# A change to a kernel

A Trainium2 kernel in Tile for eight cores. Each change is traced through the code before it is run; then its result is given, and at the end why.

## The inputs

From the reference program:

~~~python
kernel_name = 'mk_flamingo_gated_d1_seqx_r4_a2100c'
~~~

The reference program's inputs, by name, type and shape, before any split over the cores:

~~~text
x: bfloat16 [32, 128, 512]
ctx_512: bfloat16 [32, 128, 128]
g_xattn: bfloat16 [1]
g_ffn: bfloat16 [1]
L0_ffn_Wr: bfloat16 [512, 7]
L0_ffn_br: bfloat16 [7]
L0_ffn_gate_bias: bfloat16 [7]
L0_ffn_Wup: bfloat16 [7, 512, 512]
L0_ffn_bup: bfloat16 [7, 512]
L0_ffn_Wgate: bfloat16 [7, 512, 512]
L0_ffn_bgate: bfloat16 [7, 512]
L0_ffn_Wdown: bfloat16 [7, 512, 512]
L0_ffn_bdown: bfloat16 [7, 512]
L0_ffn_Wsu: bfloat16 [512, 512]
L0_ffn_bsu: bfloat16 [512]
L0_ffn_Wsg: bfloat16 [512, 512]
L0_ffn_bsg: bfloat16 [512]
L0_ffn_Wsd: bfloat16 [512, 512]
L0_ffn_bsd: bfloat16 [512]
~~~

## The kernel

This version passes the check below. Lines that stand in the diff are not repeated here, as marked.

~~~python
# ... lines 1 to 11 stand in the diff
NB = 4
E = 7
# ... lines 14 to 19 stand in the diff
    t = pool.tile([128, n], F32, name=f"rs_t{tag}")
    nc.vector.tensor_scalar(out=v[:], in0=var, scalar1=1e-5, scalar2=None, op0=ALU.add)
    nc.vector.tensor_scalar(
        out=y[:].bitcast(I32), in0=v[:].bitcast(I32), scalar1=1, scalar2=None, op0=ALU.logical_shift_right
    )
    nc.vector.tensor_scalar(
        out=y[:].bitcast(I32), in0=y[:].bitcast(I32), scalar1=-1.0, scalar2=float(0x5F3759DF), op0=ALU.mult, op1=ALU.add
# ... lines 27 to 69 stand in the diff
            nc.sync.dma_start(out=t[:], in_=ap.rearrange("(k p) n -> p k n", p=128))
            W[key] = t
# ... lines 72 to 285 stand in the diff
                if rank:
                    phys = logical_to_physical_core_id(base, arm.node_id_4)
# ... lines 288 to 302 stand in the diff
~~~

## The check

Each version is built for the chip and then run in the instruction-level simulator with its race detector on. The run must end, and the outputs must be finite and agree with the reference within bounds. A version can fail by a data race, a semaphore race, a deadlock, NaN or inf, wrong values, a read of memory that it has not written, or a refusal by the build. The simulator fills memory that was never written with NaN and refuses most reads of bytes that still belong to an earlier tile. Tile gives a tile its slot at its first write; tiles of one tag take their slots in the order in which the code first writes them, while other ready work may be reordered; a deadlock over slots is found when the kernel is built.

## Change 1, to the kernel above

~~~diff
--- before.py
+++ after.py
@@ -1,11 +1,14 @@
+from contextlib import ExitStack
 import concourse.bass as bass
 import concourse.tile as tile
-from concourse import mybir
+from concourse import dve_ops, mybir
 from concourse.libnrt import PhysicalAddress, logical_to_physical_core_id
 from concourse.replica_groups import get_dma_mask_from_physical
 F32 = mybir.dt.float32
 BF16 = mybir.dt.bfloat16
 I32 = mybir.dt.int32
+U32 = mybir.dt.uint32
+U16 = mybir.dt.uint16
 ACTF = mybir.ActivationFunctionType
 ALU = mybir.AluOpType
 AX = mybir.AxisListType
@@ -14,6 +17,7 @@
 def input_shard_spec():
     ax = ("core_a", "core_b", "hbm")
     return {"x": (ax, None, None), "ctx_512": (ax, None, None)}
+KLIM = 200.0
 def rsqrt(nc, pool, var, n, tag):
     v = pool.tile([128, n], F32, name=f"rs_v{tag}")
     y = pool.tile([128, n], F32, name=f"rs_y{tag}")
@@ -27,43 +31,41 @@
     )
     for _ in range(3):
         nc.vector.tensor_tensor(out=t[:], in0=y[:], in1=y[:], op=ALU.mult)
-        nc.vector.tensor_tensor(out=t[:], in0=t[:], in1=v[:], op=ALU.mult)
-        nc.vector.tensor_scalar(out=t[:], in0=t[:], scalar1=-0.5, scalar2=1.5, op0=ALU.mult, op1=ALU.add)
-        nc.vector.tensor_tensor(out=y[:], in0=y[:], in1=t[:], op=ALU.mult)
+        nc.vector.scalar_tensor_tensor(out=t[:], in0=t[:], scalar=-0.5, in1=v[:], op0=ALU.mult, op1=ALU.mult)
+        nc.vector.scalar_tensor_tensor(out=y[:], in0=t[:], scalar=1.5, in1=y[:], op0=ALU.add, op1=ALU.mult)
     return y
 def kernel(tc: tile.TileContext, ins: dict, outs: list) -> None:
     nc = tc.nc
     x, ctx = ins["x"], ins["ctx_512"]
     out = outs[0]
-    from contextlib import ExitStack
     with ExitStack() as st:
         const = st.enter_context(tc.tile_pool(name="const", bufs=1))
         wpool = st.enter_context(tc.tile_pool(name="w", bufs=1))
+        small = st.enter_context(tc.tile_pool(name="small", bufs=2))
+        psp = st.enter_context(tc.tile_pool(name="psp", bufs=1, space=bass.MemoryType.PSUM))
         work = st.enter_context(tc.tile_pool(name="work", bufs=2))
-        xs, cs = [], []
+        def pt(shape, dt, name):
+            return psp.tile(shape, dt, name=name, tag="pt", bufs=2)
+        def pbig(shape, name):
+            return psp.tile(shape, F32, name=name, tag="big", bufs=2)
+        def pacc(name):
+            return psp.tile([128, 2, 512], F32, name=name, tag="acc", bufs=1)
+        call = const.tile([128, NB, 128], BF16, name="call")
+        nc.sync.dma_start(out=call[:], in_=ctx[:, :, :].rearrange("b t d -> t b d"))
+        xs = []
         for b in range(NB):
             xt = const.tile([128, 512], BF16, name=f"x{b}")
-            nc.sync.dma_start(out=xt[:], in_=x[b])
+            (nc.scalar if b % 2 == 0 else nc.sync).dma_start(out=xt[:], in_=x[b])
             xs.append(xt)
-            ct = const.tile([128, 128], BF16, name=f"c{b}")
-            nc.scalar.dma_start(out=ct[:], in_=ctx[b])
-            cs.append(ct)
+        wr = const.tile([128, 4, 8], BF16, name="wr")
+        nc.gpsimd.memset(wr[:], 0.0)
+        nc.scalar.dma_start(out=wr[:, :, 0:E], in_=ins["L0_ffn_Wr"][:, :].rearrange("(k p) e -> p k e", p=128))
         gts = const.tile([128, 2], BF16, name="gts")
-        nc.scalar.dma_start(out=gts[:, 0:1], in_=ins["g_xattn"][:].partition_broadcast(128))
-        nc.scalar.dma_start(out=gts[:, 1:2], in_=ins["g_ffn"][:].partition_broadcast(128))
-        rb = const.tile([128, 2, E], BF16, name="rb")
-        nc.scalar.dma_start(out=rb[:, 0, :], in_=ins["L0_ffn_br"][:].partition_broadcast(128))
-        nc.scalar.dma_start(out=rb[:, 1, :], in_=ins["L0_ffn_gate_bias"][:].partition_broadcast(128))
-        wr = const.tile([128, 4, E], BF16, name="wr")
-        nc.scalar.dma_start(out=wr[:], in_=ins["L0_ffn_Wr"][:, :].rearrange("(k p) e -> p k e", p=128))
-        bst = const.tile([64, 128], BF16, name="bst")
-        nc.scalar.dma_start(out=bst[0:28, :], in_=ins["L0_ffn_bup"][:, :].rearrange("e (k p) -> (e k) p", p=128))
-        nc.scalar.dma_start(out=bst[28:32, :], in_=ins["L0_ffn_bsu"][:].rearrange("(k p) -> k p", p=128))
-        nc.scalar.dma_start(out=bst[32:60, :], in_=ins["L0_ffn_bgate"][:, :].rearrange("e (k p) -> (e k) p", p=128))
-        nc.scalar.dma_start(out=bst[60:64, :], in_=ins["L0_ffn_bsg"][:].rearrange("(k p) -> k p", p=128))
-        bdn = const.tile([8, 512], BF16, name="bdn")
-        nc.scalar.dma_start(out=bdn[0:7, :], in_=ins["L0_ffn_bdown"][:, :])
-        nc.scalar.dma_start(out=bdn[7:8, :], in_=ins["L0_ffn_bsd"][:].rearrange("(o h) -> o h", o=1))
+        nc.gpsimd.dma_start(out=gts[:, 0:1], in_=ins["g_xattn"][:].partition_broadcast(128))
+        nc.gpsimd.dma_start(out=gts[:, 1:2], in_=ins["g_ffn"][:].partition_broadcast(128))
+        rbb = const.tile([128, 2, E], BF16, name="rbb")
+        nc.gpsimd.dma_start(out=rbb[:, 0, :], in_=ins["L0_ffn_br"][:].partition_broadcast(128))
+        nc.gpsimd.dma_start(out=rbb[:, 1, :], in_=ins["L0_ffn_gate_bias"][:].partition_broadcast(128))
         W = {}
         def load_w(key, ap):
             t = wpool.tile([128, 4, 512], BF16, name=f"w_{key[0]}_{key[1]}")
@@ -72,214 +74,379 @@
         load_w(("u", 7), ins["L0_ffn_Wsu"][:, :])
         load_w(("g", 7), ins["L0_ffn_Wsg"][:, :])
         load_w(("d", 7), ins["L0_ffn_Wsd"][:, :])
+        bst = const.tile([64, 128], BF16, name="bst")
+        nc.gpsimd.dma_start(out=bst[0:28, :], in_=ins["L0_ffn_bup"][:, :].rearrange("e (k p) -> (e k) p", p=128))
+        nc.gpsimd.dma_start(out=bst[28:32, :], in_=ins["L0_ffn_bsu"][:].rearrange("(k p) -> k p", p=128))
+        nc.gpsimd.dma_start(out=bst[32:60, :], in_=ins["L0_ffn_bgate"][:, :].rearrange("e (k p) -> (e k) p", p=128))
+        nc.gpsimd.dma_start(out=bst[60:64, :], in_=ins["L0_ffn_bsg"][:].rearrange("(k p) -> k p", p=128))
+        bdn = const.tile([16, 512], BF16, name="bdn")
+        nc.gpsimd.memset(bdn[:], 0.0)
+        nc.gpsimd.dma_start(out=bdn[0:7, :], in_=ins["L0_ffn_bdown"][:, :])
+        nc.gpsimd.dma_start(out=bdn[7:8, :], in_=ins["L0_ffn_bsd"][:].rearrange("(o h) -> o h", o=1))
         for e in range(E):
             load_w(("u", e), ins["L0_ffn_Wup"][e])
             load_w(("g", e), ins["L0_ffn_Wgate"][e])
             load_w(("d", e), ins["L0_ffn_Wdown"][e])
+        def iota(shape, pattern, cm, name, dt=F32, base=0):
+            t = const.tile(shape, dt, name=name)
+            nc.gpsimd.iota(t[:], pattern=pattern, base=base, channel_multiplier=cm, allow_small_or_imprecise_dtypes=True)
+            return t
+        onesb = const.tile([128, 256], BF16, name="onesb")
+        nc.vector.memset(onesb[:], 1.0)
+        ident = const.tile([128, 128], BF16, name="ident")
+        nc.gpsimd.affine_select(
+            out=ident[:], in_=onesb[:, 0:128], pattern=[[-1, 128]], compare_op=ALU.is_equal, fill=0.0, base=0,
+            channel_multiplier=1)
         xnp, cp, vvs = [], [], []
-        for i in range(2):
-            t = const.tile([128, 2, 4, 4, 32], BF16, name=f"xnp{i}")
-            nc.gpsimd.memset(t[:], 0.0)
+        for b in range(NB):
+            t = const.tile([128, 8, 32], BF16, name=f"cp{b}")
+            nc.gpsimd.memset(t[:], 1.0)
+            nc.gpsimd.tensor_copy(t[:, :, 0:16], call[:, b, :].rearrange("p (k d) -> p k d", d=16))
+            cp.append(t)
+            t = const.tile([128, 8, 17], BF16, name=f"vv{b}")
+            nc.gpsimd.memset(t[:], 1.0)
+            nc.gpsimd.tensor_copy(t[:, :, 0:16], call[:, b, :].rearrange("p (k d) -> p k d", d=16))
+            vvs.append(t)
+            t = const.tile([128, 2, 4, 4, 32], BF16, name=f"xnp{b}")
+            nc.vector.memset(t[:], 0.0)
             xnp.append(t)
-            t = const.tile([128, 8, 32], BF16, name=f"cp{i}")
-            nc.gpsimd.memset(t[:], 0.0)
-            cp.append(t)
-            t = const.tile([128, 8, 17], BF16, name=f"vv{i}")
-            nc.gpsimd.memset(t[:], 1.0)
-            vvs.append(t)
-        idf = const.tile([128, 128], F32, name="idf")
-        ident = const.tile([128, 128], BF16, name="ident")
-        nc.gpsimd.memset(idf[:], 1.0)
+        ksq = const.tile([128, NB * 128], F32, name="ksq")
+        cflat = call[:].rearrange("p b d -> p (b d)")
+        nc.gpsimd.tensor_tensor(out=ksq[:], in0=cflat, in1=cflat, op=ALU.mult)
+        kn = const.tile([128, 32], F32, name="kn")
+        nc.vector.tensor_reduce(out=kn[:], in_=ksq[:].rearrange("p (k d) -> p k d", d=16), axis=AX.X, op=ALU.add)
+        kok = const.tile([128, 32], BF16, name="kok")
+        nc.vector.tensor_scalar(out=kok[:], in0=kn[:], scalar1=KLIM, scalar2=None, op0=ALU.is_le)
+        pf = pt([128, 32], F32, "pf")
+        nc.tensor.matmul(pf[:], lhsT=onesb[:, 0:128], rhs=kok[:], start=True, stop=True)
+        kmin = const.tile([128, 1], F32, name="kmin")
+        nc.vector.tensor_reduce(out=kmin[:], in_=pf[:], axis=AX.X, op=ALU.min)
+        kflag = const.tile([128, 1], I32, name="kflag")
+        nc.vector.tensor_scalar(out=kflag[:], in0=kmin[:], scalar1=127.5, scalar2=None, op0=ALU.is_lt)
+        ub = const.tile([128, 128], BF16, name="ub")
         nc.gpsimd.affine_select(
-            out=idf[:], in_=idf[:], pattern=[[-1, 128]], compare_op=ALU.is_equal, fill=0.0, base=0, channel_multiplier=1
-        )
-        nc.vector.tensor_copy(ident[:], idf[:])
+            out=ub[:], in_=onesb[:, 0:128], pattern=[[1, 128]], compare_op=ALU.is_gt, fill=0.0, base=0,
+            channel_multiplier=-1)
+        nc.vector.scalar_tensor_tensor(
+            out=ub[:], in0=ident[:], scalar=-1024.0, in1=ub[:], op0=ALU.mult, op1=ALU.add)
+        iota8 = iota([128, 8], [[1, 8]], 0, "iota8")
+        iota256 = iota([128, 256], [[1, 256]], 0, "iota256")
+        slot = iota([128, 2], [[128, 2]], 1, "slot")
+        sel = const.tile([16, E, 128], BF16, name="sel")
+        nc.gpsimd.memset(sel[:], 1.0)
+        nc.gpsimd.affine_select(
+            out=sel[:], in_=sel[:], pattern=[[-1, E], [0, 128]], compare_op=ALU.is_equal, fill=0.0, base=-8,
+            channel_multiplier=1)
+        rb = const.tile([128, 2, 8], F32, name="rb")
+        nc.vector.memset(rb[:], -1.0e30)
+        nc.vector.tensor_copy(rb[:, :, 0:E], rbb[:])
         tg = const.tile([128, 2], F32, name="tg")
         nc.scalar.activation(tg[:], gts[:], ACTF.Tanh)
-        nc.vector.tensor_scalar(out=tg[:, 1:2], in0=tg[:, 1:2], scalar1=0.5, scalar2=None, op0=ALU.mult)
-        bdn2 = const.tile([8, 512], BF16, name="bdn2")
-        nc.vector.tensor_scalar(out=bdn2[:], in0=bdn[:], scalar1=2.0, scalar2=None, op0=ALU.mult)
-        iota8 = const.tile([128, 8], F32, name="iota8")
-        nc.gpsimd.iota(iota8[:], pattern=[[1, 8]], base=0, channel_multiplier=0, allow_small_or_imprecise_dtypes=True)
         bT = const.tile([128, 64], F32, name="bT")
-        bTh = const.tile([128, 64], F32, name="bTh")
-        x1 = [const.tile([128, 512], F32, name=f"x1_{b}") for b in range(NB)]
-        xn2T = const.tile([128, 4, NB, 128], BF16, name="xn2T")
-        wts = [const.tile([128, 8], F32, name=f"wts{b}") for b in range(NB)]
-        wtT = const.tile([8, NB, 128], BF16, name="wtT")
-        with ExitStack() as ps1:
-            ps_s = ps1.enter_context(tc.tile_pool(name="ps_s", bufs=2, space=bass.MemoryType.PSUM))
-            ps_t = ps1.enter_context(tc.tile_pool(name="ps_t", bufs=2, space=bass.MemoryType.PSUM))
-            ps_o = ps1.enter_context(tc.tile_pool(name="ps_o", bufs=1, space=bass.MemoryType.PSUM))
-            pb = ps_t.tile([128, 64], BF16, name="pb", tag="pt")
-            nc.tensor.transpose(pb[:], bst[:], ident[0:64, 0:64])
-            nc.vector.tensor_copy(bT[:], pb[:])
-            nc.vector.tensor_scalar(out=bTh[:], in0=pb[:], scalar1=0.5, scalar2=None, op0=ALU.mult)
-            mv = const.tile([128, NB, 2], F32, name="mv")
+        pb = pt([128, 64], BF16, "pb")
+        nc.tensor.transpose(pb[:], bst[:], ident[0:64, 0:64])
+        nc.vector.tensor_copy(bT[:], pb[:])
+        ggs = []
+        for i in range(3):
+            t = const.tile([128, 4, 256], BF16, name=f"gg{i}")
+            nc.gpsimd.memset(t[:], 0.0)
+            ggs.append(t)
+        x1s = [const.tile([128, 2, 512], F32, name=f"x1_{g}") for g in range(2)]
+        xns = [const.tile([128, 2, 512], BF16, name=f"xn_{g}") for g in range(2)]
+        xTs = [const.tile([128, 4, 256], BF16, name=f"xT{g}") for g in range(2)]
+        posm = [const.tile([128, 2, 8], F32, name=f"posm{g}") for g in range(2)]
+        wpb = [const.tile([128, 2, 16], BF16, name=f"wpb{g}") for g in range(2)]
+        wpT = [const.tile([16, 2, 128], BF16, name=f"wpT{g}") for g in range(2)]
+        cnts = [const.tile([128, 2, 8], I32, name=f"cnt{g}") for g in range(2)]
+        mv = const.tile([128, NB, 2], F32, name="mv")
+        for b in range(NB):
+            bs = small.tile([128, 6], F32, name="bs")
+            nc.vector.bn_stats(bs[:], xs[b][:])
+            nc.vector.bn_aggr(mv[:, b, :], bs[:])
+        rstd = rsqrt(nc, const, mv[:, :, 1], NB, "a")
+        for b in range(NB):
+            for s in range(2):
+                nc.vector.tensor_scalar(
+                    out=xnp[b][:, s, :, :, 0:16].rearrange("p g k d -> p k g d"),
+                    in0=xs[b][:, s * 256 : s * 256 + 256].rearrange("p (k g d) -> p k g d", g=4, d=16),
+                    scalar1=mv[:, b, 0:1], scalar2=rstd[:, b : b + 1], op0=ALU.subtract, op1=ALU.mult,
+                )
+        def qk_transposes(b):
+            kT = work.tile([128, 2, 128], BF16, name="kT")
+            qT = work.tile([128, 2, 4, 128], BF16, name="qT")
+            pk = pt([128, 2, 128], BF16, "pk")
+            for s in range(2):
+                nc.tensor.transpose(pk[:, s, :], cp[b][:, s * 4 : s * 4 + 4, :].rearrange("p k d -> p (k d)"), ident[:])
+            nc.vector.tensor_copy(kT[:], pk[:])
+            pq = pt([128, 2, 4, 128], BF16, "pq")
+            for s in range(2):
+                for g in range(4):
+                    nc.tensor.transpose(pq[:, s, g, :], xnp[b][:, s, g].rearrange("p k d -> p (k d)"), ident[:])
+            nc.vector.tensor_copy(qT[:], pq[:])
+            return kT, qT
+        flag = nc.values_load(kflag[0:1, 0:1], min_val=0, max_val=1)
+        with tc.If(flag > 0):
             for b in range(NB):
-                bs = work.tile([128, 6], F32, name="bs")
-                nc.vector.bn_stats(bs[:], xs[b][:])
-                nc.vector.bn_aggr(mv[:, b, :], bs[:])
-            rstd = rsqrt(nc, const, mv[:, :, 1], NB, "a")
-            for b in range(NB):
-                xn, cx, vv = xnp[b % 2], cp[b % 2], vvs[b % 2]
+                kT, qT = qk_transposes(b)
                 for s in range(2):
-                    nc.vector.tensor_scalar(
-                        out=xn[:, s, :, :, 0:16].rearrange("p g k d -> p k g d"),
-                        in0=xs[b][:, s * 256 : s * 256 + 256].rearrange("p (k g d) -> p k g d", g=4, d=16),
-                        scalar1=mv[:, b, 0:1], scalar2=rstd[:, b : b + 1], op0=ALU.subtract, op1=ALU.mult,
-                    )
-                nc.gpsimd.tensor_copy(cx[:, :, 0:16], cs[b][:].rearrange("p (k d) -> p k d", d=16))
-                nc.gpsimd.tensor_copy(vv[:, :, 0:16], cs[b][:].rearrange("p (k d) -> p k d", d=16))
-                kT = work.tile([128, 2, 128], BF16, name="kT")
-                qT = work.tile([128, 2, 4, 128], BF16, name="qT")
-                pk = ps_t.tile([128, 2, 128], BF16, name="pk", tag="pt")
-                for s in range(2):
-                    nc.tensor.transpose(pk[:, s, :], cx[:, s * 4 : s * 4 + 4, :].rearrange("p k d -> p (k d)"), ident[:])
-                nc.vector.tensor_copy(kT[:], pk[:])
-                pq = ps_t.tile([128, 2, 4, 128], BF16, name="pq", tag="pt")
-                for s in range(2):
-                    for g in range(4):
-                        nc.tensor.transpose(pq[:, s, g, :], xn[:, s, g].rearrange("p k d -> p (k d)"), ident[:])
-                    nc.vector.tensor_copy(qT[:, s], pq[:, s])
-                P = work.tile([128, 8, 4, 128], BF16, name="P")
-                for s in range(2):
-                    for jp in range(2):
-                        sc = ps_s.tile([128, 2, 512], F32, name="sc")
-                        for jj in range(2):
-                            j = jp * 2 + jj
-                            nc.tensor.matmul(
-                                sc[:, jj, :], lhsT=kT[32 * j : 32 * j + 16, s, :],
-                                rhs=qT[32 * j : 32 * j + 16, s].rearrange("p g t -> p (g t)"), start=True, stop=True,
-                            )
-                        k0 = s * 4 + jp * 2
-                        nc.scalar.activation(
-                            P[:, k0 : k0 + 2].rearrange("p a g t -> p a (g t)"), sc[:], ACTF.Exp, scale=0.25
-                        )
-                ao = work.tile([128, 512], F32, name="ao")
-                rec = work.tile([128, 32], F32, name="rec")
-                for hf in range(2):
-                    po = ps_o.tile([128, 16, 17], F32, name="po")
-                    for kk in range(4):
+                    mneg = small.tile([128, 4, 4], F32, name="mneg")
+                    for j in range(4):
+                        ps = pt([128, 4, 128], F32, "ps")
                         for g in range(4):
                             nc.tensor.matmul(
-                                po[:, kk * 4 + g, :], lhsT=P[:, hf * 4 + kk, g, :], rhs=vv[:, hf * 4 + kk, :],
-                                start=True, stop=True,
-                            )
-                    r = rec[:, hf * 16 : hf * 16 + 16]
-                    nc.vector.reciprocal(r, po[:, :, 16])
-                    nc.vector.tensor_scalar(out=r, in0=r, scalar1=tg[:, 0:1], scalar2=None, op0=ALU.mult)
-                    nc.vector.tensor_tensor(
-                        out=ao[:, hf * 256 : hf * 256 + 256].rearrange("p (h d) -> p h d", d=16),
-                        in0=po[:, :, 0:16], in1=r.unsqueeze(2).to_broadcast([128, 16, 16]), op=ALU.mult,
+                                ps[:, g, :], lhsT=qT[32 * j : 32 * j + 16, s, g, :], rhs=kT[32 * j : 32 * j + 16, s, :],
+                                start=True, stop=True)
+                        nc.vector.tensor_reduce(out=mneg[:, :, j], in_=ps[:], axis=AX.X, op=ALU.max)
+                    nc.vector.tensor_scalar(
+                        out=xnp[b][:, s, :, :, 16], in0=mneg[:], scalar1=-1.0, scalar2=None, op0=ALU.mult)
+        def attention(b):
+            kT, qT = qk_transposes(b)
+            P = work.tile([128, 8, 512], BF16, name="P")
+            for s in range(2):
+                for jp in range(2):
+                    sc = pbig([128, 2, 512], "sc")
+                    for jj in range(2):
+                        j = jp * 2 + jj
+                        nc.tensor.matmul(
+                            sc[:, jj, :], lhsT=kT[32 * j : 32 * j + 17, s, :],
+                            rhs=qT[32 * j : 32 * j + 17, s].rearrange("p g t -> p (g t)"), start=True, stop=True,
+                        )
+                    k0 = s * 4 + jp * 2
+                    nc.scalar.activation(P[:, k0 : k0 + 2, :], sc[:], ACTF.Exp, scale=0.25)
+            pa = pacc("po")
+            po = pa[:, :, 0:272].rearrange("p f (h d) -> p f h d", d=17)
+            for k in range(8):
+                for g in range(4):
+                    nc.tensor.matmul(
+                        po[:, k // 4, (k % 4) * 4 + g, :], lhsT=P[:, k, g * 128 : (g + 1) * 128],
+                        rhs=vvs[b][:, k, :], start=True, stop=True,
                     )
-                nc.vector.tensor_tensor(out=x1[b][:], in0=ao[:], in1=xs[b][:], op=ALU.add)
-                bs2 = work.tile([128, 6], F32, name="bs2")
-                mv2 = work.tile([128, 2], F32, name="mv2")
-                nc.vector.bn_stats(bs2[:], x1[b][:])
-                nc.vector.bn_aggr(mv2[:], bs2[:])
-                rs2 = rsqrt(nc, work, mv2[:, 1:2], 1, "b")
-                xn2 = work.tile([128, 512], BF16, name="xn2")
+            rec = small.tile([128, 2, 16], F32, name="rec")
+            nc.vector.reciprocal(rec[:], po[:, :, :, 16])
+            nc.vector.tensor_scalar(out=rec[:], in0=rec[:], scalar1=tg[:, 0:1], scalar2=None, op0=ALU.mult)
+            ao = work.tile([128, 512], F32, name="ao")
+            nc.vector.tensor_tensor(
+                out=ao[:].rearrange("p (f h d) -> p f h d", f=2, d=16),
+                in0=po[:, :, :, 0:16], in1=rec[:].unsqueeze(3).to_broadcast([128, 2, 16, 16]), op=ALU.mult,
+            )
+            nc.gpsimd.tensor_tensor(out=x1s[b // 2][:, b % 2, :], in0=ao[:], in1=xs[b][:], op=ALU.add)
+        def ln2_router(g):
+            x1, xT = x1s[g], xTs[g]
+            mv2 = small.tile([128, 2, 2], F32, name="mv2")
+            for t in range(2):
+                bs2 = small.tile([128, 6], F32, name="bs2")
+                nc.vector.bn_stats(bs2[:], x1[:, t, :])
+                nc.vector.bn_aggr(mv2[:, t, :], bs2[:])
+            rs2 = rsqrt(nc, small, mv2[:, :, 1], 2, "b")
+            pg = pt([128, 2, 8], F32, "pg")
+            for t in range(2):
+                xn2 = xns[g][:, t, :]
                 nc.vector.tensor_scalar(
-                    out=xn2[:], in0=x1[b][:], scalar1=mv2[:, 0:1], scalar2=rs2[:],
+                    out=xn2, in0=x1[:, t, :], scalar1=mv2[:, t, 0:1], scalar2=rs2[:, t : t + 1],
                     op0=ALU.subtract, op1=ALU.mult,
                 )
-                px = ps_t.tile([128, 4, 128], BF16, name="px", tag="pt")
+                px = pt([128, 4, 128], BF16, "px")
                 for k in range(4):
                     nc.tensor.transpose(px[:, k, :], xn2[:, k * 128 : (k + 1) * 128], ident[:])
-                nc.vector.tensor_copy(xn2T[:, :, b, :], px[:])
-                pg = ps_t.tile([128, E], F32, name="pg", tag="pt")
+                nc.vector.tensor_copy(xT[:, :, t * 128 : (t + 1) * 128], px[:])
+            for t in range(2):
                 for k in range(4):
-                    nc.tensor.matmul(pg[:], lhsT=xn2T[:, k, b, :], rhs=wr[:, k, :], start=(k == 0), stop=(k == 3))
-                gate = work.tile([128, 8], F32, name="gate")
-                bg = work.tile([128, 8], F32, name="bg")
-                nc.vector.memset(gate[:, 7:8], -3.0e38)
-                nc.vector.memset(bg[:, 7:8], -3.0e38)
-                nc.vector.tensor_tensor(out=gate[:, 0:7], in0=pg[:], in1=rb[:, 0, :], op=ALU.add)
-                nc.vector.tensor_tensor(out=bg[:, 0:7], in0=gate[:, 0:7], in1=rb[:, 1, :], op=ALU.add)
-                mx = work.tile([128, 8], F32, name="mx")
-                mi = work.tile([128, 8], mybir.dt.uint32, name="mi")
-                nc.vector.max_with_indices(mx[:], mi[:], bg[:])
-                mif = work.tile([128, 2], F32, name="mif")
-                nc.vector.tensor_copy(mif[:], mi[:, 0:2])
-                oh = work.tile([128, 2, 8], F32, name="oh")
-                gs = work.tile([128, 2], F32, name="gs")
-                junk = work.tile([128, 2, 8], F32, name="junk")
-                for i in range(2):
-                    nc.vector.tensor_scalar(
-                        out=oh[:, i, :], in0=iota8[:], scalar1=mif[:, i : i + 1], scalar2=None, op0=ALU.is_equal
+                    nc.tensor.matmul(
+                        pg[:, t, :], lhsT=xT[:, k, t * 128 : (t + 1) * 128], rhs=wr[:, k, :],
+                        start=(k == 0), stop=(k == 3),
                     )
-                    nc.vector.tensor_tensor(out=junk[:, i, :], in0=oh[:, i, :], in1=gate[:], op=ALU.mult)
-                nc.vector.tensor_reduce(out=gs[:], in_=junk[:], axis=AX.X, op=ALU.add)
-                d = work.tile([128, 2], F32, name="d")
+            gate = small.tile([128, 2, 8], F32, name="gate")
+            bg = small.tile([128, 2, 8], F32, name="bg")
+            nc.vector.tensor_tensor(
+                out=gate[:], in0=pg[:], in1=rb[:, 0:1, :].to_broadcast([128, 2, 8]), op=ALU.add)
+            nc.vector.tensor_tensor(
+                out=bg[:], in0=gate[:], in1=rb[:, 1:2, :].to_broadcast([128, 2, 8]), op=ALU.add)
+            mx = small.tile([128, 2, 8], F32, name="mx")
+            mi = small.tile([128, 2, 8], U32, name="mi")
+            for t in range(2):
+                nc.vector.max_with_indices(mx[:, t, :], mi[:, t, :], bg[:, t, :])
+            mif = small.tile([128, 2, 2], F32, name="mif")
+            nc.vector.tensor_copy(mif[:], mi[:, :, 0:2])
+            oh = small.tile([128, 2, 2, 8], F32, name="oh")
+            nc.vector.tensor_tensor(
+                out=oh[:].rearrange("p t i e -> p (t i) e"), in0=iota8[:].unsqueeze(1).to_broadcast([128, 4, 8]),
+                in1=mif[:].rearrange("p t i -> p (t i)").unsqueeze(2).to_broadcast([128, 4, 8]), op=ALU.is_equal,
+            )
+            M = small.tile([128, 2, 8], BF16, name="M")
+            nc.vector.tensor_tensor(out=M[:], in0=oh[:, :, 0, :], in1=oh[:, :, 1, :], op=ALU.add)
+            pp = pt([128, 3, 8], F32, "pp")
+            nc.tensor.matmul(pp[:, 2, :], lhsT=onesb[:, 0:128], rhs=M[:, 0, :], start=True, stop=False)
+            nc.tensor.matmul(pp[:, 2, :], lhsT=onesb[:, 0:128], rhs=M[:, 1, :], start=False, stop=True)
+            nc.tensor.matmul(pp[:, 0, :], lhsT=ub[:], rhs=M[:, 0, :], start=True, stop=True)
+            nc.tensor.matmul(pp[:, 1, :], lhsT=ub[:], rhs=M[:, 1, :], start=True, stop=False)
+            nc.tensor.matmul(pp[:, 1, :], lhsT=onesb[:, 0:128], rhs=M[:, 0, :], start=False, stop=True)
+            big = small.tile([128, 8], F32, name="bigc")
+            nc.vector.tensor_scalar(out=cnts[g][:, 0, :], in0=pp[:, 2, :], scalar1=1.0, scalar2=None, op0=ALU.max)
+            nc.vector.tensor_scalar(
+                out=big[:], in0=pp[:, 2, :], scalar1=128.5, scalar2=511.0, op0=ALU.is_gt, op1=ALU.mult)
+            nc.vector.tensor_scalar(out=cnts[g][:, 1, :], in0=big[:], scalar1=1.0, scalar2=None, op0=ALU.add)
+            nc.vector.tensor_scalar(out=posm[g][:], in0=pp[:, 0:2, :], scalar1=1024.0, scalar2=None, op0=ALU.add)
+            nc.vector.tensor_copy(wpb[g][:, :, 8:16], posm[g][:])
+            Mh = small.tile([128, 2, 8], F32, name="Mh")
+            nc.vector.tensor_scalar(out=Mh[:], in0=M[:], scalar1=0.5, scalar2=None, op0=ALU.mult)
+            mg = small.tile([128, 2, 8], F32, name="mg")
+            nc.vector.tensor_tensor(out=mg[:], in0=Mh[:], in1=gate[:], op=ALU.mult)
+            gs = small.tile([128, 2], F32, name="gs")
+            nc.vector.tensor_reduce(out=gs[:], in_=mg[:], axis=AX.X, op=ALU.add)
+            z = small.tile([128, 2, 8], F32, name="z")
+            nc.vector.tensor_tensor(
+                out=z[:], in0=gate[:], in1=gs[:].unsqueeze(2).to_broadcast([128, 2, 8]), op=ALU.subtract)
+            nc.scalar.activation(z[:], z[:], ACTF.Tanh)
+            nc.vector.scalar_tensor_tensor(
+                out=wpb[g][:, :, 0:8], in0=z[:], scalar=1.0, in1=Mh[:], op0=ALU.add, op1=ALU.mult)
+            nc.vector.memset(wpb[g][:, :, 7:8], 1.0)
+            pw = pt([16, 2, 128], BF16, "pw")
+            for t in range(2):
+                nc.tensor.transpose(pw[:, t, :], wpb[g][:, t, :], ident[:])
+            nc.vector.tensor_copy(wpT[g][:], pw[:])
+        regs = {}
+        def load_regs(g):
+            for e in range(E):
+                c = cnts[g]
+                n = nc.tensor.value_load(c[0:1, 0, e : e + 1], min_val=1, max_val=256)
+                n2 = nc.tensor.value_load(c[0:1, 1, e : e + 1], min_val=1, max_val=512)
+                r, r2 = nc.tensor.shape_register(g * 14 + 2 * e), nc.tensor.shape_register(g * 14 + 2 * e + 1)
+                nc.tensor.move_shape([r, r2], [[(1, n)], [(1, n2)]])
+                regs["pe", g, e], regs["pe2", g, e] = r, r2
+                for eng, nm in ((nc.scalar, "act"), (nc.vector, "dve")):
+                    n = eng.value_load(c[0:1, 0, e : e + 1], min_val=1, max_val=256)
+                    r, r2 = eng.shape_register(g * 14 + 2 * e), eng.shape_register(g * 14 + 2 * e + 1)
+                    if nm == "act":
+                        n2 = eng.value_load(c[0:1, 1, e : e + 1], min_val=1, max_val=512)
+                        eng.move_shape([r, r2], [[(1, n)], [(1, n2)]])
+                        regs["act", g, e], regs["act2", g, e] = r, r2
+                    else:
+                        eng.move_shape([r, r2], [[(1, n)], [(1, n), (256, 4)]])
+                        regs["dve1", g, e], regs["dve", g, e] = r, r2
+        def dyn(ap, key, g, e):
+            return ap if e == 7 else ap.shape_from_register(regs[key, g, e])
+        state = {}
+        def stage_d(i, g, e):
+            s = state[i] = {}
+            if e == 7:
+                s["x"] = xTs[g]
+                return
+            S = work.tile([128, 2, 256], BF16, name="S", bufs=3)
+            for t in range(2):
+                nc.gpsimd.tensor_scalar(
+                    out=S[:, t, :], in0=iota256[:], scalar1=posm[g][:, t, e : e + 1], scalar2=None, op0=ALU.is_equal)
+            ps = pt([128, 512], F32, "pst")
+            nc.tensor.matmul(
+                ps[:, 0:256], lhsT=sel[:, e, :], rhs=wpT[g][:].rearrange("p t c -> p (t c)"), start=True, stop=True)
+            for c in range(2):
+                for t in range(2):
+                    nc.tensor.matmul(
+                        ps[:, 256 + c : 257 + c], lhsT=S[:, t, c * 128 : (c + 1) * 128], rhs=wpb[g][:, t, e : e + 1],
+                        start=(t == 0), stop=(t == 1))
+            ST = work.tile([128, 2, 256], BF16, name="ST", bufs=4)
+            for c in range(2):
                 nc.vector.tensor_scalar(
-                    out=d[:, 0:1], in0=gs[:, 0:1], scalar1=gs[:, 1:2], scalar2=0.5, op0=ALU.subtract, op1=ALU.mult
-                )
-                nc.vector.tensor_scalar(out=d[:, 1:2], in0=d[:, 0:1], scalar1=-1.0, scalar2=None, op0=ALU.mult)
-                nc.scalar.activation(d[:], d[:], ACTF.Tanh)
-                nc.vector.tensor_scalar(out=d[:], in0=d[:], scalar1=0.5, scalar2=0.5, op0=ALU.mult, op1=ALU.add)
-                w0 = work.tile([128, 8], F32, name="w0")
-                nc.vector.tensor_scalar(out=w0[:], in0=oh[:, 0, :], scalar1=d[:, 0:1], scalar2=None, op0=ALU.mult)
-                nc.vector.scalar_tensor_tensor(
-                    out=wts[b][:], in0=oh[:, 1, :], scalar=d[:, 1:2], in1=w0[:], op0=ALU.mult, op1=ALU.add
-                )
-                nc.vector.memset(wts[b][:, 7:8], 1.0)
-                wb = work.tile([128, 8], BF16, name="wb")
-                nc.vector.tensor_copy(wb[:], wts[b][:])
-                nc.vector.tensor_scalar(out=wts[b][:], in0=wts[b][:], scalar1=tg[:, 1:2], scalar2=None, op0=ALU.mult)
-                pw = ps_t.tile([8, 128], BF16, name="pw", tag="pt")
-                nc.tensor.transpose(pw[:], wb[:], ident[:])
-                nc.vector.tensor_copy(wtT[:, b, :], pw[:])
-        res = const.tile([128, NB, 512], BF16, name="res")
-        with ExitStack() as ps2:
-            ps_u = ps2.enter_context(tc.tile_pool(name="ps_u", bufs=2, space=bass.MemoryType.PSUM))
-            ps_g = ps2.enter_context(tc.tile_pool(name="ps_g", bufs=2, space=bass.MemoryType.PSUM))
-            ps_d = ps2.enter_context(tc.tile_pool(name="ps_d", bufs=2, space=bass.MemoryType.PSUM))
-            for e in [7, 0, 1, 2, 3, 4, 5, 6]:
-                u = work.tile([128, 4, 512], BF16, name="u")
-                g = work.tile([128, 4, 512], BF16, name="g")
+                    out=ST[:, c, :], in0=ps[:, 0:256], scalar1=slot[:, c : c + 1], scalar2=None, op0=ALU.is_equal)
+            pr = small.tile([128, 2], F32, name="pr", bufs=4)
+            nc.vector.tensor_copy(pr[:], ps[:, 256:258])
+            px = pbig([128, 4, 256], "pxg")
+            for m in range(4):
+                for t in range(2):
+                    nc.tensor.matmul(
+                        dyn(px[:, m, :], "pe", g, e), lhsT=xns[g][:, t, m * 128 : (m + 1) * 128],
+                        rhs=dyn(S[:, t, :], "pe", g, e), start=(t == 0), stop=(t == 1))
+            xg = work.tile([128, 4, 256], BF16, name="xg")
+            nc.vector.tensor_copy(dyn(xg[:], "dve", g, e), dyn(px[:], "dve", g, e))
+            s["x"], s["ST"], s["pr"] = xg, ST, pr
+        def ffn_up(i, g, e, kind, src):
+            p = pbig([128, 4, 256], "p" + kind)
+            for m in range(4):
+                for k in range(4):
+                    nc.tensor.matmul(
+                        dyn(p[:, m, :], "pe", g, e), lhsT=W[kind, e][:, k, m * 128 : (m + 1) * 128],
+                        rhs=dyn(src[:, k, :], "pe", g, e), start=(k == 0), stop=(k == 3))
+            return p
+        def stage_u(i, g, e):
+            s = state[i]
+            p = ffn_up(i, g, e, "u", s["x"])
+            s["u"] = work.tile([128, 4, 256], BF16, name="u")
+            for m in range(4):
+                nc.vector.tensor_scalar(
+                    out=dyn(s["u"][:, m, :], "dve1", g, e), in0=dyn(p[:, m, :], "dve1", g, e),
+                    scalar1=bT[:, e * 4 + m : e * 4 + m + 1], scalar2=None, op0=ALU.add)
+        def stage_g(i, g, e):
+            s = state[i]
+            p = ffn_up(i, g, e, "g", s["u"])
+            sg = work.tile([128, 4, 256], BF16, name="sg")
+            for m in range(4):
+                nc.scalar.activation(
+                    dyn(sg[:, m, :], "act", g, e), dyn(p[:, m, :], "act", g, e), ACTF.Silu,
+                    bias=bT[:, 32 + e * 4 + m : 33 + e * 4 + m])
+            s["gg"] = gg = ggs[i % 3]
+            if e == 7:
+                nc.vector.tensor_tensor(out=gg[:], in0=sg[:], in1=s["u"][:], op=ALU.mult)
+            else:
                 for m in range(4):
-                    pu = ps_u.tile([128, 512], F32, name="pu")
+                    nc.vector.custom_op(
+                        dve_ops.TENSOR_TENSOR_REDUCE, out=dyn(gg[:, m, :], "dve1", g, e),
+                        in0=dyn(sg[:, m, :], "dve1", g, e), in1=dyn(s["u"][:, m, :], "dve1", g, e), s0=0.0, s1=1.0)
+        def first(g):
+            if g in accs:
+                return False
+            accs[g] = pacc(f"acc{g}")
+            return True
+        accs = {}
+        def stage_dn(i, g, e):
+            s = state[i]
+            gg = s["gg"]
+            if e == 7:
+                st0 = first(g)
+                for t in range(2):
                     for k in range(4):
                         nc.tensor.matmul(
-                            pu[:], lhsT=W["u", e][:, k, m * 128 : (m + 1) * 128],
-                            rhs=xn2T[:, k].rearrange("p b t -> p (b t)"), start=(k == 0), stop=(k == 3),
-                        )
-                    nc.scalar.activation(u[:, m, :], pu[:], ACTF.Identity, bias=bT[:, e * 4 + m : e * 4 + m + 1])
-                for m in range(4):
-                    pgt = ps_g.tile([128, 512], F32, name="pgt")
-                    for k in range(4):
-                        nc.tensor.matmul(
-                            pgt[:], lhsT=W["g", e][:, k, m * 128 : (m + 1) * 128], rhs=u[:, k, :],
-                            start=(k == 0), stop=(k == 3),
-                        )
-                    c = 32 + e * 4 + m
-                    th = work.tile([128, 512], BF16, name="th")
-                    nc.scalar.activation(th[:], pgt[:], ACTF.Tanh, scale=0.5, bias=bTh[:, c : c + 1])
-                    a = work.tile([128, 512], BF16, name="a")
-                    nc.vector.scalar_tensor_tensor(
-                        out=a[:], in0=pgt[:], scalar=bT[:, c : c + 1], in1=u[:, m, :], op0=ALU.add, op1=ALU.mult
-                    )
-                    nc.vector.scalar_tensor_tensor(
-                        out=g[:, m, :], in0=th[:], scalar=1.0, in1=a[:], op0=ALU.add, op1=ALU.mult
-                    )
-                for b in range(NB):
-                    pd = ps_d.tile([128, 512], F32, name="pd")
-                    for k in range(4):
-                        nc.tensor.matmul(
-                            pd[:], lhsT=g[:, k, b * 128 : (b + 1) * 128], rhs=W["d", e][:, k, :],
-                            start=(k == 0), stop=(k == 3 and e != 7),
-                        )
-                    if e == 7:
-                        nc.tensor.matmul(pd[:], lhsT=wtT[:, b, :], rhs=bdn2[:], start=False, stop=True)
-                    nc.vector.scalar_tensor_tensor(
-                        out=res[:, b, :] if e == 6 else x1[b][:], in0=pd[:], scalar=wts[b][:, e : e + 1], in1=x1[b][:],
-                        op0=ALU.mult, op1=ALU.add,
-                    )
-        every = const.tile([128, 7, NB, 512], BF16, name="every")
-        o4 = out[:, :, :].rearrange("(r b) t h -> r t b h", b=NB)
-        with tc.collective(replica_groups=[list(range(8))], shared_outs=[every[:]], sems=1) as cc:
-            (recv,) = cc.sems
+                            accs[g][:, t, :], lhsT=gg[:, k, t * 128 : (t + 1) * 128], rhs=W["d", 7][:, k, :],
+                            start=st0 and k == 0, stop=False)
+                    nc.tensor.matmul(accs[g][:, t, :], lhsT=wpT[g][:, t, :], rhs=bdn[:], start=False, stop=False)
+                return
+            y = work.tile([128, 2, 512], BF16, name="y", bufs=3)
+            for c in range(2):
+                py = pt([128, 512], F32, "py")
+                for k in range(4):
+                    o, w = py[:], W["d", e][:, k, :]
+                    if c:
+                        o, w = o.shape_from_register(regs["pe2", g, e]), w.shape_from_register(regs["pe2", g, e])
+                    nc.tensor.matmul(
+                        o, lhsT=gg[:, k, c * 128 : (c + 1) * 128], rhs=w, start=(k == 0), stop=(k == 3))
+                if c == 0:
+                    nc.scalar.mul(y[:, 0, :], py[:], s["pr"][:, 0:1])
+                else:
+                    r = regs["act2", g, e]
+                    nc.scalar.activation(
+                        y[:, 1, :].shape_from_register(r), py[:].shape_from_register(r), ACTF.Identity, scale=s["pr"][:, 1:2])
+            s["y"] = y
+        def stage_c(i, g, e, last):
+            s = state[i]
+            if e == 7:
+                return
+            st0 = first(g)
+            for c in range(2):
+                for t in range(2):
+                    o, w = accs[g][:, t, :], s["y"][:, c, :]
+                    if c:
+                        o, w = o.shape_from_register(regs["pe2", g, e]), w.shape_from_register(regs["pe2", g, e])
+                    nc.tensor.matmul(
+                        o, lhsT=s["ST"][:, c, t * 128 : (t + 1) * 128], rhs=w, start=st0 and c == 0,
+                        stop=last and c == 1)
+        every = nc.dram_tensor("every", [2, 7, 128, 2, 512], BF16)
+        o4 = out[:, :, :].rearrange("(r g b) t h -> g r t b h", g=2, b=2)
+        def finish_group(g, cc):
+            res = work.tile([128, 2, 512], BF16, name="res")
+            for t in range(2):
+                nc.vector.scalar_tensor_tensor(
+                    out=res[:, t, :], in0=accs[g][:, t, :], scalar=tg[:, 1:2], in1=x1s[g][:, t, :],
+                    op0=ALU.mult, op1=ALU.add)
+            ev = every[g]
+            recv = cc.sems[g]
             for arm in tc.SwitchCoreId([mybir.EngineType.Pool], n=256):
                 rank = arm.logical % 8
                 base = arm.logical - rank
@@ -288,15 +455,43 @@
                     pa = PhysicalAddress.from_phys(phys, node_id=arm.node_id_4)
                     mask = get_dma_mask_from_physical(arm.pa.phys, phys)
                     cc.remote_dma(
-                        every[:, rank - 1], res[:], remote_sem=recv, pid=pa.pnc, routing_id=pa.rid, dma_engine_mask=mask
-                    )
+                        ev[rank - 1], res[:], remote_sem=recv, pid=pa.pnc, routing_id=pa.rid,
+                        dma_engine_mask=mask)
                 else:
-                    cc.wait_entry_barrier(synchronizes=[every[:]])
+                    if g == 0:
+                        cc.wait_entry_barrier(synchronizes=[every[:, :, :, :, :]])
                     n = 0
                     for r in range(1, 8):
                         sp = logical_to_physical_core_id(base + r, arm.node_id_4)
                         n += bin(get_dma_mask_from_physical(sp, arm.pa.phys)).count("1")
-                    nc.gpsimd.dma_start(out=o4[0], in_=res[:])
-                    cc.wait_inc(recv, n, acquire=[every[:]])
+                    nc.gpsimd.dma_start(out=o4[g, 0], in_=res[:])
+                    cc.wait_inc(recv, n, acquire=[ev])
                     for r in range(1, 8):
-                        nc.gpsimd.dma_start(out=o4[r], in_=every[:, r - 1])
+                        nc.gpsimd.dma_start(out=o4[g, r], in_=ev[r - 1])
+        attention(0)
+        attention(1)
+        ln2_router(0)
+        load_regs(0)
+        attention(2)
+        attention(3)
+        ln2_router(1)
+        load_regs(1)
+        jobs = [(0, 7)] + [(0, e) for e in range(E)] + [(1, 0), (1, 7)] + [(1, e) for e in range(1, E)]
+        N = len(jobs)
+        with tc.collective(replica_groups=[list(range(8))], shared_outs=[every[:, :, :, :, :]], sems=2) as cc:
+            for i in range(-2, N + 2):
+                if 0 <= i + 2 < N:
+                    stage_d(i + 2, *jobs[i + 2])
+                if 0 <= i + 1 < N:
+                    stage_u(i + 1, *jobs[i + 1])
+                if 0 <= i < N:
+                    stage_g(i, *jobs[i])
+                if 0 <= i - 1 < N:
+                    stage_dn(i - 1, *jobs[i - 1])
+                if 0 <= i - 2 < N:
+                    j = i - 2
+                    g, e = jobs[j]
+                    last = j + 1 == N or jobs[j + 1][0] != g
+                    stage_c(j, g, e, last)
+                    if last:
+                        finish_group(g, cc)
~~~

### Trace

1. Hunks in order.
   - Imports, `KLIM`: names only.
   - `rsqrt`: three DVE ops per round become two.
   - Setup: PSUM tags `pt` (2), `big` (2), `acc` (1). `call` replaces four context tiles. `wr` and `bdn` are padded. Small loads move to gpsimd.
   - Constants: `ub`, `sel`, `slot`, `iota256`, `kflag`, `ggs`, per-group tiles.
   - Attention: an `If` that fills row 16 of each head block, with 17-row score matmuls.
   - Router: positions, counts and weights per group of 256 tokens.
   - Experts: gathered tokens, shape registers, a five-stage pipeline over 16 jobs.
   - Output: `every` becomes DRAM, with two sends on two semaphores.

2. `rsqrt`. t = y·y, then (t·-0.5)·v, then (t+1.5)·y. This is the same Newton step. All operands are F32 in SBUF.

3. PSUM space. `pt`: the largest tile is `[128, 2, 4, 128]` BF16 or `[128, 512]` F32, 2 KiB, so 2 banks. `big`: 4 KiB, so 4 banks. `acc`: `[128, 2, 512]` F32, so 2 banks. The total is 8, exactly full.

4. SBUF, near enough to add. Weights: 24 × 4096 = 98304 B. Large constants: x 4096, call 1024, xnp 8192, cp 2048, vv 1088, ksq 2048, gg 6144, x1 8192, xn 4096, xT 4096, sel 1792, iota256 1024, bdn 1024, wpT 1024, onesb 512, and about 2500 for the rest: near 48900 B. Work: kT 1024, qT 4096, P 16384, ao 4096, S 3072, ST 4096, xg 4096, u 4096, sg 4096, y 6144, res 4096 = 55296 B. Small: about 3 KiB. The sum is near 205500 B against about 212992, a margin of roughly 7 KiB.

5. Attention scale. Does row 16 hold a valid value when the `If` is skipped? `cp` is set to 1.0 and its first 16 columns are overwritten, so the k row is 1. `xnp` is set to 0, so the q row is 0 and the score is unchanged. Without the guard the squared key norm is at most 200. A normalized head slice is below about 22.7, so the exponent is at most 0.25·22.7·14.2, near 80, below fp32 overflow even summed over 128 keys. With the guard, `mneg` is `[p, g, j]`, matching `xnp[b][:, s, :, :, 16]`. Neither branch overflows.

6. `po` layout. `pa[:, :, 0:272]` puts 16 × 17 columns in each bank. Each matmul starts and stops alone, so cleared bits harm nothing. Head index `(k % 4) * 4 + g` in half `k // 4` gives column k·64 + g·16 + d, as the query rearrange has it. The product has three free dims per operand at most.

7. Positions. `ub[k, m]` is 1 for m > k and -1024 on the diagonal. A selected token gets its rank minus 1024; after `+1024` it is its rank. An unselected one is at least 1024 and matches no slot of 256. Tile 1 adds the ones-matmul over tile 0. The groups of `pp` finish one after another, so each `start=True` comes after the earlier sum is complete. Ranks up to 255 are exact in BF16, so columns 8:16 of `wpb` survive the transpose. `sel[8+e, e, :]` picks row 8+e.

8. Weights. `gs` is half the sum of the two chosen gates, z = ±(a-b)/2, and `(tanh+1)·0.5` is the two-way softmax. The padded expert 7 has gate -1e30: `Mh` is 0, so the product is 0; tanh gives -1 and the weight is 0, then `memset` sets 1.0. Rows 8..15 of `wpT` meet zero rows of `bdn`. `Silu` is unscaled, so dropping the factors 0.5 and 2.0 agrees.

9. Short counts. With count 100: n = 100, n2 = 1. `gg` columns 100..255 hold zeros or an earlier job's finite data, because `ggs` is set to 0 first. `pr` is 0 in empty slots, so `y` is 0 there. `py` for c = 1 writes one column, and the activation and the combine read one column through registers loaded from the same counts. With count 200, n2 = 512 and both halves are full. With count 0, n = 1 and slot 0 is all zero. No unwritten byte is read.

10. Chunk accumulation in `big`. For each m, k = 0..3 runs to its stop before the next m starts in that bank. Only flags clear, never data, as the Trainium skill says of PSUM, so the finished m keeps its sum.

11. `acc` slot and order. Jobs: 0 is (0,7), 1..7 are (0,0..6), 8 is (1,0), 9 is (1,7). At i = 9, `stage_dn(8)` has e = 0 and touches no accumulator; then `stage_c(7)` and `finish_group(0)` read `accs[0]`. At i = 10, `stage_dn(9)` makes `accs[1]`. Its start matmuls cover each whole bank, then `stage_c(8)` adds. The single slot is therefore handed over after its last read in code order.

12. Pipeline buffers. xg and u have two live at once with two slots. gg has two of three, y two of three. `pr(j)` is written at i = j-2 and read at j+1: four live, four slots. `ST(j)` is written at j-2 and read at j+2, after `stage_d(j+4)`: five live at i = 3 (jobs 1..5) against `bufs=4`.

13. Is that a slot deadlock? `ST(5)` needs `stage_c(1)`. That needs `y(1)`, made at i = 2, and `accs[0]`, first written at i = 1; it does not need `ST(5)`. Strict code order on PE and DVE would block: the g matmuls wait on a `big` slot behind DVE evacuations queued after `ST(5)`. But other ready work may be reordered, and the combine is ready, so it can issue and free the slot. Meanwhile `pst(5)` keeps one `pt` slot; `y(1)` is already out of PSUM, so the second is not needed by the combine. At i = 12 the same holds for jobs 10..14. With job 9 skipped, i = 10 and 11 hold only four. The cycle is not closed.

14. Collective. Each group uses `cc.sems[g]` and its own `every[g]`; rank 0 waits for n increments with `acquire=[ev]` before reading. `o4[g, r]` is `[t, b, h]`, matching `[128, 2, 512]`. The entry barrier covers both halves and runs first on rank 0. Rank 0's Pool waits at group 0 on the other ranks' sends, which need nothing back from its later `S` work. The skill treats a remote DMA into HBM as an ordinary destination. Whether the builder accepts a raw DRAM tensor here is not shown.

15. Engine legality. The gpsimd ops read only SBUF. PSUM is read by DVE and ACT, one PSUM input each. The custom op and 28 shape registers per engine rest on the builder; the Trainium skill does not say their limits.

16. Weighing. Arithmetic, written bytes and accumulator handover all close. The riskiest access is the fifth live `ST` with four slots, closed by `stage_c(1)` depending only on `y(1)` and `accs[0]`. What remains is builder acceptance of shape registers, the custom op and the DRAM share. The forecast is a pass, with slot deadlock or a build refusal as the alternatives.

Verdict before the run: it passes the check (chance of passing: 67 in 100).

### Result

The version passed the check.

## Why change 1 passed

A near version read memory that it had not written, or went out of bounds:

~~~text
concourse.bass_interp.WorkerFailure: Worker process crashed during simulation: 1 (exit code 1), 2 (exit code 1), 3 (exit code 1), 4 (exit code 1), 5 (exit code 1), 6 (exit code 1), 7 (exit code 1), 8 (exit code 1)
Worker 1 raised RuntimeError: Attempt to read data for psum tensor pxg_1890 (id: 82) accessed memory that's potentially conflicting with
- sc_1332 (line 50, id: 73)
(The other workers' errors are in this exception's `raised`, and on stderr.)
~~~

From that version to this one (the hunks that bear on the fault; 2 others are left out):

~~~diff
--- before.py
+++ after.py
@@ -314,15 +314,14 @@
                 nc.tensor.move_shape([r, r2], [[(1, n)], [(1, n2)]])
                 regs["pe", g, e], regs["pe2", g, e] = r, r2
-                n = nc.scalar.value_load(c[0:1, 0, e : e + 1], min_val=1, max_val=256)
-                r = nc.scalar.shape_register(g * 7 + e)
-                nc.scalar.move_shape([r], [[(1, n)]])
-                regs["act", g, e] = r
-                n = nc.vector.value_load(c[0:1, 0, e : e + 1], min_val=1, max_val=256)
-                n2 = nc.vector.value_load(c[0:1, 1, e : e + 1], min_val=1, max_val=512)
-                if g == 0:
-                    regs["rv", e] = [nc.vector.shape_register(3 * e + k) for k in range(3)]
-                r = regs["rv", e]
-                nc.vector.move_shape(r, [[(1, n), (256, 4)], [(1, n2)], [(1, n)]])
-                regs["dve", g, e], regs["dve2", g, e], regs["dve1", g, e] = r
+                for eng, nm in ((nc.scalar, "act"), (nc.vector, "dve")):
+                    n = eng.value_load(c[0:1, 0, e : e + 1], min_val=1, max_val=256)
+                    r, r2 = eng.shape_register(g * 14 + 2 * e), eng.shape_register(g * 14 + 2 * e + 1)
+                    if nm == "act":
+                        n2 = eng.value_load(c[0:1, 1, e : e + 1], min_val=1, max_val=512)
+                        eng.move_shape([r, r2], [[(1, n)], [(1, n2)]])
+                        regs["act", g, e], regs["act2", g, e] = r, r2
+                    else:
+                        eng.move_shape([r, r2], [[(1, n)], [(1, n), (256, 4)]])
+                        regs["dve1", g, e], regs["dve", g, e] = r, r2
         def dyn(ap, key, g, e):
             return ap if e == 7 else ap.shape_from_register(regs[key, g, e])
~~~

The easiest place to break is the agreement between PE, which writes `px` through `regs["pe", g, e]`, and DVE, which copies it out through `regs["dve", g, e]`. Both must hold the same group's count.

`load_regs(0)` and `load_regs(1)` both stand before the job loop. In the near version DVE made its registers only `if g == 0`, and `r = regs["rv", e]` gave both groups the same three. `load_regs(1)` rewrote them before any group 0 job, while PE kept separate ones. Where group 1's count for an expert is the larger, group 0's copy reads `pxg` columns that PE never wrote. Those bytes of the `big` slot were last written as `sc`, the pair that the message names. Where it is smaller, DVE would leave columns of the new `xg` tile unwritten that PE reads, so that read is likely refused too.

Here `eng.shape_register(g * 14 + 2 * e)` and its successor give DVE indices 0 to 13 for group 0 and 14 to 27 for group 1, the numbering PE already had. The count that bounds the write then also bounds the read. The overwrite follows from the code. The rule that such a read is refused is the check's, confirmed by the message. Which expert and counts failed is not printed.

On a chip. No chip run of this version is shown, and a pass in the simulator leaves that open.

The trace in hindsight. Step 9 comes nearest: it says the registers are "loaded from the same counts". It does not ask whether group 1's loads overwrite group 0's registers, and step 15 counts "28 shape registers per engine" without that use. Step 16 therefore names `ST` as the riskiest access and misses the register reuse that broke the near version.

Step 14 is false in "The skill treats a remote DMA into HBM as an ordinary destination": in its hang condition the Trainium skill counts one as the semaphore write that ends it.

The result settles the doubts of steps 13 to 15: five live `ST` tiles on four slots do not deadlock the build, and the DRAM share, custom op and shape registers are accepted. Those steps leaned on reordering or the builder.

To carry over. When run-time shapes come from registers loaded for several groups before any group is processed, check on each engine that the register index includes the group and that producer and consumer hold the same group's count.
